# A change to a kernel

A Trainium2 kernel in Tile for eight cores. Each change is traced through the code before it is run; then its result is given, and at the end why.

## The inputs

From the reference program:

~~~python
kernel_name = 'mk_rec_standalone_d1_rec_r8_5ce131'
_drawn_inputs = setup_float32
def setup_float32(seed: int=0):
    np.random.seed(seed)
    _w = jnp.asarray
    def _rec_inputs():
        import jax
        import jax.numpy as jnp
        _rk = jax.random.key(0)
        r_inputs = -0.00171016 + 1.00035 * jax.random.normal(jax.random.fold_in(_rk, 1), (512, 40, 32), jnp.float32)
        return r_inputs
    r_inputs = _rec_inputs()
    def _L0_rec_setup():
        import jax, jax.numpy as jnp
        import numpy as np
        B, F0, K = (256, 40, 32)
        CIN_SIZE = [200, 200]
        def _cin(inputs, params):
            Bb, F0_, Kk = inputs.shape
            res = inputs
            outs = []
            for wq, wk, wv, cw in params:
                x0_wk = inputs * wk
                x0_wv = inputs * wv
                xi_wq = res * wq
                phi = jnp.einsum('bfk,bgk->bkfg', x0_wk, xi_wq)
                alpha = jax.nn.softmax(phi, axis=2)
                x = alpha * jnp.transpose(x0_wv, (0, 2, 1))[:, :, :, None]
                x = x.reshape(Bb, Kk, -1)
                out = jnp.einsum('bkc,cj->bjk', x, cw[0])
                outs.append(out)
                res = out
            cat = jnp.concatenate(outs, axis=1)
            return cat.sum(axis=-1)
        key = jax.random.key(0)
        ks = jax.random.split(key, 1 + 4 * len(CIN_SIZE))
        field_num = [F0] + CIN_SIZE
        d = {'inputs': jax.random.normal(ks[0], (B, F0, K), dtype=jnp.float32)}
        for i in range(len(CIN_SIZE)):
            d[f'wq{i}'] = jax.random.normal(ks[1 + 4 * i], (1, field_num[i], K), dtype=jnp.float32) * 0.05
            d[f'wk{i}'] = jax.random.normal(ks[2 + 4 * i], (1, F0, K), dtype=jnp.float32) * 0.05
            d[f'wv{i}'] = jax.random.normal(ks[3 + 4 * i], (1, F0, K), dtype=jnp.float32) * 0.05
            lim = (6.0 / (F0 * field_num[i] + field_num[i + 1])) ** 0.5
            d[f'cw{i}'] = jax.random.uniform(ks[4 + 4 * i], (1, F0 * field_num[i], field_num[i + 1]), minval=-lim, maxval=lim, dtype=jnp.float32)
        return d
    _L0_rec_all = _L0_rec_setup()
    _L0_rec_in = {k: v for k, v in _L0_rec_all.items() if k in ('wq0', 'wk0', 'wv0', 'cw0', 'wq1', 'wk1', 'wv1', 'cw1')}
    del _L0_rec_all
    return {'r_inputs': r_inputs, 'L0_rec_wq0': _L0_rec_in['wq0'], 'L0_rec_wk0': _L0_rec_in['wk0'], 'L0_rec_wv0': _L0_rec_in['wv0'], 'L0_rec_cw0': _L0_rec_in['cw0'], 'L0_rec_wq1': _L0_rec_in['wq1'], 'L0_rec_wk1': _L0_rec_in['wk1'], 'L0_rec_wv1': _L0_rec_in['wv1'], 'L0_rec_cw1': _L0_rec_in['cw1']}
def setup_float32(seed=0):
    import zlib
    import numpy as np
    out = dict(_drawn_inputs(seed))
    spreads = {}
    factors = {'L0_rec_wq0': 8.0, 'L0_rec_wk0': 8.0, 'L0_rec_wq1': 64.0, 'L0_rec_wk1': 64.0}
    for name, (base, spread) in spreads.items():
        noise = np.random.default_rng([zlib.crc32(name.encode()), seed]).standard_normal(out[name].shape)
        drawn = base * np.exp(spread * noise) if base else spread * noise
        out[name] = jnp.asarray(drawn.astype(out[name].dtype))
    for name, factor in factors.items():
        out[name] = (out[name] * factor).astype(out[name].dtype)
    return out
def setup_inputs():
    return {k: jnp.asarray(v).astype(jnp.bfloat16) for k, v in setup_float32(0).items()}
~~~

## The kernel

This version passes the check below. Parts that the changes do not touch are left out, as marked.

~~~python
import numpy as np
import concourse.bass as bass
import concourse.tile as tile
from concourse import mybir
BF = mybir.dt.bfloat16
F32 = mybir.dt.float32
AF = mybir.ActivationFunctionType
OP = mybir.AluOpType
AX = mybir.AxisListType
def input_shard_spec():
    return {"r_inputs": (("core_a", "core_b", "hbm"), None, None)}
def _consts():
# ... lines 13 to 26 left out
    for b2 in range(2):
# ... lines 28 to 49 left out
def kernel(tc, ins, outs):
# ... lines 51 to 53 left out
    V, S, T, G = nc.vector, nc.scalar, nc.tensor, nc.gpsimd
    Q = nc.sync
# ... lines 56 to 60 left out
    def v(t, off, *dims, p0=0, pn=None):
        base = t[:]
        ps, pc = base.ap[0]
        pn = pc - p0 if pn is None else pn
        return bass.AP(base.tensor, base.offset + p0 * ps + off, [[ps, pn]] + [list(q) for q in dims])
# ... lines 66 to 68 left out
    with contextlib.ExitStack() as es:
        P = lambda name, bufs, **kw: es.enter_context(tc.tile_pool(name=name, bufs=bufs, **kw))
# ... lines 71 to 75 left out
        big = P("big", 3, space=bass.MemoryType.PSUM)
        pa = P("pa", 1, space=bass.MemoryType.PSUM)
        pb = P("pb", 1, space=bass.MemoryType.PSUM)
        def bankA():
            return pa.tile([128, 512], F32, name="pa")
        def bankB():
            return pb.tile([128, 512], F32, name="pb")
        def bankL2():
            return big.tile([128, 2, 512], F32, name="big")
        def bankL():
            t = big.tile([128, 2, 512], F32, name="big")
            return t[:, 0, :]
        S.preload_act_table_set("natural_log_exp_and_others")
        ct = cp.tile([128, ctab.shape[1]], BF, name="ct")
# ... lines 90 to 95 left out
        def C(n, p0=0, pn=128):
            o, w = cn[n]
            return ct[p0:p0 + pn, o:o + w]
# ... lines 99 to 101 left out
        def F(n, j=0, w=1):
            o, _ = fn[n]
            return ft[:, o + j:o + j + w]
        Q.dma_start(out=xn[:, 0:8, :], in_=d(x, 0, [32, 80], [2560, 8], [1, 32]))
        S.dma_start(out=wn[0:40, 2, :], in_=ins["L0_rec_wv0"][0, :, :])
        Q.dma_start(out=ct[:, 0:NC1], in_=ctab_d[:, 0:NC1])
        S.dma_start(out=wn[40:80, 2, :], in_=ins["L0_rec_wv0"][0, :, :])
        Q.dma_start(out=wn[0:40, 0, :], in_=ins["L0_rec_wk0"][0, :, :])
        S.dma_start(out=ft[:], in_=ftab_d[:])
        Q.dma_start(out=wn[0:40, 1, :], in_=ins["L0_rec_wq0"][0, :, :])
        S.dma_start(out=wn[0:40, 3, :], in_=ins["L0_rec_wk1"][0, :, :])
        Q.dma_start(out=ct[:, NC1:NC2], in_=ctab_d[:, NC1:NC2])
        S.dma_start(out=wqn[:], in_=d(ins["L0_rec_wq1"], 0, [32, 100], [3200, 2], [1, 32]))
        S.dma_start(out=wn[0:40, 4, :], in_=ins["L0_rec_wv1"][0, :, :])
# ... lines 116 to 152 left out
        def weights0():
# ... lines 154 to 156 left out
            for i in range(4):
                kh, b2 = divmod(i, 2)
# ... lines 159 to 169 left out
        def weights2():
# ... lines 171 to 174 left out
            for i in range(4):
                kh, b2 = divmod(i, 2)
                T.matmul(wis[32 * i:32 * i + 32, 0:40], lhsT=v(wd, kh * 128, [1, 32]),
                         rhs=C("I", 0, 40)[:, 0:40], start=True, stop=True, skip_group_check=True)
            V.tensor_scalar(wks[:, 1, :], wis[:, 0:40], F("sgn"), None, OP.mult)
            wps = bankB()
            for kh in range(2):
                T.matmul(wps[:, kh * 40:kh * 40 + 40], lhsT=v(wd, (2 + kh) * 128, [1, 128]),
                         rhs=C("I", 0, 40)[:, 0:40], start=True, stop=True)
            wv1m = cp.tile([128, 2, 2, 2, 40], BF, name="wv1m")
            for g in range(2):
                V.tensor_tensor(wv1m[:, g], v(wps, 0, [40, 2], [0, 2], [1, 40]), CB("m8", [0, 2], [0, 2], [1, 40]), OP.mult)
            wt.update(wv1m=wv1m)
        def weights1():
            wqd = hp.tile([100, 2, 2, 16, 8], BF, name="wqd", tag="qq", bufs=2)
            V.tensor_copy(v(wqd, 0, [128, 4], [8, 16], [1, 8]), v(wqn, 0, [16, 4], [1, 16], [0, 8]))
            wqp = bankB()
            for gh in range(2):
                for kh in range(2):
                    T.matmul(wqp[:, kh * 200 + gh * 100:kh * 200 + gh * 100 + 100], lhsT=v(wqd, (gh * 2 + kh) * 128, [1, 128]),
                             rhs=C("I", 0, 100)[:, 0:100], start=True, stop=True)
            wq1r = cp.tile([128, 400], BF, name="wq1r")
            V.tensor_copy(wq1r[:], wqp[:, 0:400])
            wt["wq1r"] = wq1r
        st = {}
        hi = tc.high_priority
        def vload(h0, n):
            for h in range(h0, h0 + n):
                vn = hp.tile([80, 2, 16, 8], BF, name="vn")
                V.tensor_tensor(v(vn, 0, [128, 2], [1, 8], [8, 16]), v(xn, h * 256, [16, 2], [32, 8], [1, 16]),
                                v(wn, 64, [16, 2], [0, 8], [1, 16]), OP.mult)
                Q.dma_start(out=d(Vd, h * 20480, [128, 80], [10240, 2], [1, 128]), in_=vn[:])
            for c in range(4):
                Q.dma_start(out=d(Wd, c * 24576 + h0 * 1536, [384, n * 4], [6144, 4], [1, 384]),
                            in_=d(Vd, h0 * 20480 + C0[c] * 128, [5120, n * 4], [1280, 4], [1, 384]))
        def vread(h):
            vxa = hp.tile([128, 4, 10, 128], BF, name="vxa", bufs=1)
            for i in range(4):
                Q.dma_start(out=v(vxa, i * 1280, [1, 1280]), in_=d(Vd, h * 20480 + i * 5120, [1280, 4], [0, 32], [1, 1280]))
            vxb = hp.tile([128, 4, 384], BF, name="vxb", bufs=1)
            Q.dma_start(out=v(vxb, 0, [1, 1536]), in_=d(Wd, h * 1536, [6144, 16], [0, 8], [1, 1536]))
            st["vx", h] = vxa, vxb
        def preheat(n):
            L = bankL2()
            for u in range(n):
                T.matmul(L[:, u % 2, 0:400], lhsT=C("I"), rhs=ct[:, 0:400], start=True, stop=True, skip_group_check=True)
        def prep(h, first=False, steady=False):
# ... lines 222 to 228 stand in the diff
                for i in range(4):
                    kh, b2 = divmod(i, 2)
                    T.matmul(xi[32 * i:32 * i + 32, g * 40:g * 40 + 40], lhsT=v(xd, (g * 2 + kh) * 128, [1, 32]),
                             rhs=C("I", 0, 80)[:, b2 * 40:b2 * 40 + 40], start=True, stop=True, skip_group_check=True)
            xr = hp.tile([128, 32, 40], BF, name="xr", bufs=4)
            q0 = hp.tile([128, 32, 40], BF, name="q0", bufs=1)
            a0s = hp.tile([128, 8, 40], BF, name="a0s", bufs=1)
            a1d = hp.tile([128, 8, 40, 2], BF, name="a1d", bufs=4)
            def amake(l):
                tmp = hp.tile([128, 8, 40], F32, name="atmp", bufs=1)
                V.tensor_tensor(tmp[:], v(xi, 0, [40, 8], [1, 40]), v(wks, l * 40, [0, 8], [1, 40]), OP.mult)
                mx = hp.tile([128, 8], F32, name="amx", bufs=2)
                V.tensor_reduce(mx[:], tmp[:], AX.X, OP.max)
                if l == 0:
                    V.tensor_tensor(a0s[:], tmp[:], v(mx, 0, [1, 8], [0, 40]), OP.subtract)
                else:
                    V.tensor_tensor(a1d[:], v(tmp, 0, [40, 8], [1, 40], [0, 2]), v(mx, 0, [1, 8], [0, 40], [0, 2]), OP.subtract)
            amake(0)
# ... lines 247 to 252 stand in the diff
                    kh, b2 = divmod(i, 2)
                    T.matmul(L[:, w // 8, w % 8 * 40:w % 8 * 40 + 40], lhsT=v(xd, (g * 2 + kh) * 128, [1, 128]),
                             rhs=C("I", 0, 80)[:, b2 * 40:b2 * 40 + 40], start=True, stop=True, skip_group_check=True)
                S.copy(v(xr, u * 640, [320, 2], [1, 320]), v(L, 0, [512, 2], [1, 320]))
                V.tensor_tensor(v(q0, u * 640, [160, 4], [1, 160]), v(xr, u * 640, [160, 4], [1, 160]),
                                v(wq0s, 0, [0, 4], [1, 160]), OP.mult)
            for fj in range(4):
                V.tensor_scalar(v(qbb, fj * 8, [32, 32], [1, 8]), v(q0, 32, [40, 32], [1, 8]),
                                F("mfj", fj), 0.0, OP.mult, OP.max)
# ... lines 262 to 270 stand in the diff
                    T.matmul(ab[32 * fj:32 * fj + 32, i * 80:i * 80 + 80], lhsT=C("I")[:, 32 * i:32 * i + 32],
                             rhs=v(a0s, fj * 10, [40, 8], [1, 10]), start=True, stop=True, skip_group_check=True)
            aB = hp.tile([128, 8, 4, 10], BF, name="aB", bufs=1)
            with hi():
                V.tensor_copy(v(aB, 0, [10, 4], [40, 8], [1, 10]), v(ab, 0, [80, 4], [10, 8], [1, 10]))
            st["xr", h], st["a1d", h] = xr, a1d
            st["e0", h] = (ep.tile([128, 4, 10, 128], BF, name="e0a", bufs=2), ep.tile([128, 4, 3, 128], BF, name="e0b", bufs=2))
            for hh in range(2):
                V.tensor_tensor(v(dB, hh * 2560, [160, 16], [10, 16], [1, 10]), v(aB, hh * 160, [10, 16], [0, 16], [1, 10]),
# ... lines 280 to 286 stand in the diff
        def l0unit(h, hh, u):
            e0a, e0b = st["e0", h]
            L = big.tile([128, 2, 512], F32, name="big")
            if u < 4:
                i = u
                for j in range(2):
                    for w in range(2):
                        blk = (hh * 4 + j * 2 + w) * 4 + i
                        for fj in range(4):
                            T.matmul(v(L, j * 512 + w, [32, 10], [2, 16], p0=32 * fj, pn=32),
                                     lhsT=v(qn, blk * 40, [1, 32], p0=32 * fj, pn=32),
                                     rhs=v(dB, blk * 160, [1, 10], [10, 16], p0=32 * fj, pn=32),
                                     start=True, stop=True, skip_group_check=True)
                S.activation(v(e0a, i * 1280 + hh * 4, [2, 2], [8, 160], [1, 2]), v(L, 0, [512, 2], [2, 160], [1, 2]), AF.Exp)
            else:
                for i in range(4):
                    for g in range(4):
                        blk = (hh * 4 + g) * 4 + i
                        for c in range(4):
                            T.matmul(v(L, i * 256 + g, [64, 3], [4, 16], p0=32 * c, pn=32), lhsT=v(qbb, blk * 32, [1, 32]),
                                     rhs=v(dB, blk * 160 + C0[c], [1, 3], [10, 16]), start=True, stop=True, skip_group_check=True)
                S.activation(v(e0b, hh * 4, [384, 4], [8, 48], [1, 4]), v(L, 0, [256, 4], [4, 48], [1, 4]), AF.Exp)
        def l0rest(h, first=False):
# ... lines 310 to 312 left out
            def norm(i):
                V.tensor_tensor(e0a[:, i], e0a[:, i], v(r0, i * 128, [0, 10], [1, 128]), OP.mult)
                V.tensor_tensor(e0a[:, i], e0a[:, i], vxa[:, i], OP.mult)
            def normb():
                V.tensor_tensor(e0b[:], e0b[:], v(r0, 512, [128, 4], [0, 3], [1, 128]), OP.mult)
                V.tensor_tensor(e0b[:], e0b[:], v(vxb, 0, [384, 4], [1, 384]), OP.mult)
            def inv(sp, o, n):
                S.activation(v(sp, 0, [1, n]), v(sp, 0, [1, n]), AF.Ln)
                S.activation(v(r0, o, [1, n]), v(sp, 0, [1, n]), AF.Exp, scale=-1.0)
            def sumb(sp):
                for f in range(3):
                    T.matmul(v(sp, 0, [1, 512]), lhsT=C("SC" if f < 2 else "SB"), rhs=v(e0b, f * 128, [384, 4], [1, 128]),
                             start=(f == 0), stop=(f == 2), skip_group_check=True)
            o0 = hp.tile([128, 4, 200], BF, name="o0", bufs=1)
            qs = hp.tile([128, 4, 2, 200], BF, name="qs", bufs=1)
            Os = {}
            def contract(n0, n1):
                for nn in range(n0, n1):
                    i, n = divmod(nn, 13)
                    i2, w = divmod(i, 2)
                    if n == 0 and w == 0 and not first:
                        Os[i2] = bankB()
                    O = Os[i2]
                    l, r = (e0a[:, i, n, :], cw0a[:, n, :]) if n < 10 else (e0b[:, i, n - 10, :], cw0b[:, n - 10, :])
                    T.matmul(v(O, w * 200, [1, 200]), lhsT=l, rhs=r, start=(n == 0), stop=(n == 12), skip_group_check=True)
                    if n == 12 and w == 1:
                        qq = hp.tile([128, 2, 200], BF, name="qq", bufs=2)
# ... lines 340 to 346 stand in the diff
                            V.tensor_scalar(v(qs, i2 * 800, [400, 2], [1, 200]), qq[:], 0.0, None, OP.max)
# ... lines 348 to 353 stand in the diff
                for u in us[:4]:
                    l0unit(*u)
                sp = bankA()
                sumb(sp)
                inv(sp, 512, 512)
                normb()
                wq1r = wt["wq1r"]
                for i in range(4):
                    sp = (bankB, bankA)[i % 2]()
                    for f in range(10):
                        T.matmul(sp[:, 0:128], lhsT=C("SA"), rhs=e0a[:, i, f, :], start=(f == 0), stop=(f == 9))
                    inv(sp, i * 128, 128)
                    with hi():
                        norm(i)
                    if i == 2:
                        OL = bankL2()
                        Os[0], Os[1] = OL[:, 0, :], OL[:, 1, :]
                        contract(0, 13)
                    for u in us[4 + 2 * i:6 + 2 * i]:
# ... lines 373 to 425 stand in the diff
            with hi():
                V.tensor_copy(mine[32 * h:32 * h + 16, 0:200], pp[32 * h:32 * h + 16, 0:200])
        def l1pre(q):
# ... lines 429 to 438 stand in the diff
            def lmm(o, g, i, f5):
                T.matmul(o, lhsT=v(d1, g * 640 + f5 * 128, [1, 128], p0=32 * i, pn=32),
                         rhs=v(q1, (ql * 2 + g) * 200, [1, 200], p0=32 * i, pn=32), start=True, stop=True, skip_group_check=True)
            Ls = [bankL2() for _ in range(2)]
            for f in range(2 if gs is None else 1):
                for i in range(4):
                    g, f5 = (n // 2, n % 2 * 2 + f) if n < 4 else (f if gs is None else gs, 4)
                    lmm(Ls[i // 2][:, i % 2, f * 200:f * 200 + 200], g, i, f5)
            for j in range(2):
                if n < 4:
                    S.activation(v(e1, n // 2 * 4000 + j * 2000 + n % 2 * 400, [1000, 2], [1, 400]),
                                 v(Ls[j], 0, [512, 2], [1, 400]), AF.Exp)
                elif gs is None:
                    S.activation(v(e1, j * 2000 + 800, [1000, 2], [4000, 2], [1, 200]),
                                 v(Ls[j], 0, [512, 2], [200, 2], [1, 200]), AF.Exp)
# ... lines 454 to 462 stand in the diff
                        T.matmul(sp[32 * t:32 * t + 32, 0:200], lhsT=C(f"dK{b2}"),
                                 rhs=v(e1, (t * 2 + b2) * 1000 + f5 * 200, [1, 200]),
                                 start=(f5 == 0 and b2 == 0), stop=(f5 == 4 and b2 == 1), skip_group_check=True)
            st["tsp", g] = sp
        def tailR(g):
            sp = st["tsp", g]
            S.activation(sp[64 * g:64 * g + 64, 0:200], sp[64 * g:64 * g + 64, 0:200], AF.Ln)
# ... lines 470 to 473 left out
            S.activation(r1[64 * g:64 * g + 64, :], sp[64 * g:64 * g + 64, 0:200], AF.Exp, scale=-1.0)
            L = bankL2()
            for b in range(4):
                T.matmul(L[:, b // 2, b % 2 * 200:b % 2 * 200 + 200], lhsT=C(f"R{b}", 64 * g, 64), rhs=r1[64 * g:64 * g + 64, :],
                         start=True, stop=True, skip_group_check=True)
            S.copy(v(rr, g * 800, [400, 2], [1, 400]), v(L, 0, [512, 2], [1, 400]))
        def tailN(g):
            e1, rr = st["e1", 15], st["trr"]
            for t in (2 * g, 2 * g + 1):
                V.tensor_tensor(v(e1, t * 2000, [1000, 2], [200, 5], [1, 200]), v(e1, t * 2000, [1000, 2], [200, 5], [1, 200]),
                                v(rr, t * 400, [200, 2], [0, 5], [1, 200]), OP.mult)
        def tailK(g):
            e1, vs = st["e1", 15], vsel[1]
            xa, xb = st["xa"]
            kp = (bankA, bankB)[g]()
            for part in range(2):
                fr = range(4) if part == 0 else (4,)
                for kh in range(2):
                    for f5 in fr:
                        for b in (2 * g, 2 * g + 1):
                            blk = b // 2 * 4 + kh * 2 + b % 2
                            T.matmul(kp[32 * b:32 * b + 32, part * 200:part * 200 + 200],
                                     lhsT=v(vs, blk * 192 + (160 if part else f5 * 32), [1, 32]),
                                     rhs=v(e1, blk * 1000 + f5 * 200, [1, 200]),
                                     start=(f5 == fr[0] and kh == 0), stop=(f5 == fr[-1] and kh == 1), skip_group_check=True)
            xs = qp.tile([128, 2, 200], BF, name="xs")
            with hi():
                V.tensor_copy(xs[64 * g:64 * g + 64], kp[64 * g:64 * g + 64, 0:400].rearrange("p (a b) -> p a b", a=2))
            for b in (2 * g, 2 * g + 1):
# ... lines 503 to 518 stand in the diff
            r1 = qp.tile([128, 200], BF, name="r1")
            S.activation(r1[:], sp[:, 0:200], AF.Exp, scale=-1.0)
            Q.dma_start(out=d(Rd[q], 0, [200, 8], [1600, 16], [1, 200]), in_=r1[:])
            rr = qp.tile([128, 8, 200], BF, name="rr")
            Q.dma_start(out=v(rr, 0, [1, 1600]), in_=d(Rd[q], 0, [0, 8], [1600, 16], [1, 1600]))
            st["rr", q] = rr
        def l1norm(q):
            h, ql = divmod(q, 4)
            e1, rr, vs = st["e1", q], st["rr", q], vsel[q % 2]
            V.tensor_tensor(v(vs, 0, [192, 8], [40, 5], [1, 8]), v(st["xr", h], ql * 320, [40, 8], [8, 5], [1, 8]),
                            v(wt["wv1m"], 0, [40, 8], [8, 5], [1, 8]), OP.mult)
# ... lines 530 to 552 stand in the diff
            for a in range(2):
                Q.dma_start(out=d(Xd[h], ql * 4 * 12800 + a * 6400, [12800, 4], [1, 6400]), in_=xs[:, a, :])
        def finload(h, nb):
            xa = hp.tile([128, 16, 50], BF, name="xa", bufs=1)
            xb = hp.tile([80, 16, 20], BF, name="xb", bufs=1)
            Q.dma_start(out=v(xa, 0, [50, nb], [1, 50]), in_=d(Xd[h], 0, [50, 128], [12800, nb], [1, 50]))
            Q.dma_start(out=v(xb, 0, [20, nb], [1, 20]), in_=d(Xd[h], 6400, [20, 80], [12800, nb], [1, 20]))
            st["xa"] = xa, xb
# ... lines 561 to 569 stand in the diff
                T.matmul(fp[32 * i:32 * i + 32, 0:200], lhsT=C("Z"), rhs=cw1a[:, 0, :], start=True, stop=False, skip_group_check=True)
            seq = [[("a", c) for c in range(50) if c % 4 == i] + [("b", c) for c in range(20) if c % 4 == i] for i in range(4)]
            for n in range(max(len(s) for s in seq)):
                for i in range(4):
                    if n >= len(seq[i]):
                        continue
                    ty, c = seq[i][n]
                    if ty == "a":
                        lhsT, rhs = v(xa, c, [50, 16]), cw1a[:, c, :]
                    else:
# ... lines 580 to 594 stand in the diff
            with hi():
                if h < 3:
# ... lines 597 to 621 stand in the diff
        def units(h):
            return [(h, hh, u) for hh in range(2) for u in range(5)]
        g0 = prep(0, True)
        next(g0)
        vload(0, 1)
        vread(0)
        weights0()
        cwload(st["vx", 0][0][:, 0, 0, 0:1])
        next(g0)
        next(g0)
# ... lines 632 to 634 left out
        r0g = l0rest(0, True)
        next(r0g)
        g1 = prep(1)
        next(g1)
        next(g1)
        next(r0g)
        l1pre(0)
# ... lines 642 to 652 stand in the diff
                G.tensor_copy(cw1a[:, n * 10, 0:1], st["d1", n + 1][:, 0, 0, 0:1])
                G.dma_start(out=v(cw1a, n * 2000, [1, 2000]), in_=d(cw1, n * 2000, [10000, 128], [1, 2000]))
                yield
# ... lines 656 to 722 stand in the diff
            tailN(0)
            tailK(0)
            tailN(1)
            tailK(1)
            run(fin(3))
        every2 = hp.tile([16, 8, 200], BF, name="every2", tag="qs", bufs=1)
        every = hp.tile([128, 8, 400], BF, name="every", tag="vxa", bufs=1)
        with tc.collective(replica_groups=[list(range(8))], shared_outs=[every[:]], sems=1) as cc:
            (recv,) = cc.sems
            cc.remote_dma_broadcast_einops(every[:], mine[:], remote_sem=recv, repeat="R p f -> S p R f")
            cc.wait_inc(recv, 16, acquire=[every[:]])
        with tc.collective(replica_groups=[list(range(8))], shared_outs=[every2[:]], sems=1) as cc:
            (recv,) = cc.sems
            cc.remote_dma_broadcast_einops(every2[:], mine2[:], remote_sem=recv, repeat="R p f -> S p R f")
            cc.wait_inc(recv, 16, acquire=[every2[:]])
        for h in range(4):
            n = 400 if h < 3 else 200
            Q.dma_start(out=d(out, h * 16 * 400, [400, 16], [64 * 400, 8], [1, n]),
                        in_=v(every, 0, [400, 8], [1, n], p0=32 * h, pn=16))
        Q.dma_start(out=d(out, 48 * 400 + 200, [400, 16], [64 * 400, 8], [1, 200]), in_=every2[:])
~~~

## The check

Each version is built for the chip and then run in the instruction-level simulator with its race detector on. The run must end, and the outputs must be finite and agree with the reference within bounds. A version can fail by a data race, a semaphore race, a deadlock, NaN or inf, wrong values, a read of memory that it has not written, or a refusal by the build. The simulator fills memory that was never written with NaN and refuses most reads of bytes that still belong to an earlier tile. Tile gives a tile its slot at its first write; tiles of one tag take their slots in the order in which the code first writes them, while other ready work may be reordered; a deadlock over slots is found when the kernel is built.

## Change 1, to the kernel above

~~~diff
--- before.py
+++ after.py
@@ -222,7 +222,7 @@
             xd = hp.tile([80, 8, 2, 8, 16], BF, name="xd", tag="xd", bufs=1)
             with hi():
                 V.tensor_copy(v(xd, 0, [128, 16], [16, 8], [1, 16]), v(xn, h * 256, [16, 16], [0, 8], [1, 16]))
-            yield 1
+            yield 0.8, 1.5
             wks, wq0s = wt["wks"], wt["wq0s"]
             xi = bankB() if steady else bankA()
             for g in range(8):
@@ -247,6 +247,8 @@
             if not first:
                 amake(1)
             for u in range(2):
+                if steady:
+                    yield 0.5, 0, 0.6
                 L = big.tile([128, 2, 512], F32, name="big")
                 for w in range(16):
                     g, i = divmod(u * 16 + w, 4)
@@ -262,9 +264,7 @@
             V.tensor_scalar(v(qn, 0, [1, 1280]), v(q0, 0, [1, 1280]), 0.0, None, OP.max)
             if first:
                 preheat(10)
-            yield 0
-            yield 0
-            yield 1
+            yield 0.3, 3.5
             ab = bankB() if steady or first else bankA()
             for i in range(4):
                 for fj in range(4):
@@ -280,7 +280,7 @@
                                 CB("mkk", [0, 16], [10, 16], [1, 10]), OP.mult)
             if first:
                 preheat(8)
-            yield 0
+            yield 0, 4.0
             if first:
                 amake(1)
             st["p", h] = True
@@ -340,7 +340,7 @@
                         with hi():
                             V.tensor_copy(o0[:, 2 * i2:2 * i2 + 2, :], v(O, 0, [200, 2], [1, 200]))
                             V.tensor_tensor(qq[:], o0[:, 2 * i2:2 * i2 + 2, :], v(wq1r, i2 * 200, [0, 2], [1, 200]), OP.mult)
-                        if first:
+                        if h < 2:
                             Os["q", i2] = qq
                             continue
                         with hi():
@@ -348,6 +348,13 @@
                             V.tensor_scalar(v(qs, i2 * 800 + 200, [400, 2], [1, 200]), qq[:], -1.0, 0.0, OP.mult, OP.max)
                         Q.dma_start(out=d(Qd[h], i2 * 102400, [200, 128], [25600, 4], [1, 200]), in_=v(qs, i2 * 800, [200, 4], [1, 200]))
                         Q.dma_start(out=v(q1, 0, [1, 1600], p0=64 * i2, pn=64), in_=d(Qd[h], i2 * 102400, [1600, 64], [1, 1600]))
+            def qsel(gp):
+                L = bankL2()
+                for g4 in range(4):
+                    for i in range(4):
+                        T.matmul(L[32 * i:32 * i + 32, g4 // 2, g4 % 2 * 200:g4 % 2 * 200 + 200], lhsT=C(f"Q{gp * 4 + g4}"),
+                                 rhs=Os["q", i // 2][:, i % 2, :], start=True, stop=True, skip_group_check=True)
+                S.activation(v(q1, gp * 800, [400, 2], [1, 400]), v(L, 0, [512, 2], [1, 400]), AF.Relu)
             st["q1", h] = q1 = hp.tile([128, 8, 200], BF, name="q1")
             if first:
                 us = [(h, hh, u) for u in (4, 0, 1, 2, 3) for hh in range(2)]
@@ -373,53 +380,50 @@
                         l0unit(*u)
                     if i == 2:
                         contract(13, 26)
-                yield 1
+                yield 0, 0
                 contract(26, 52)
-                for gp in range(2):
-                    L = bankL2()
-                    for g4 in range(4):
-                        for i in range(4):
-                            T.matmul(L[32 * i:32 * i + 32, g4 // 2, g4 % 2 * 200:g4 % 2 * 200 + 200], lhsT=C(f"Q{gp * 4 + g4}"),
-                                     rhs=Os["q", i // 2][:, i % 2, :], start=True, stop=True, skip_group_check=True)
-                    S.activation(v(q1, gp * 800, [400, 2], [1, 400]), v(L, 0, [512, 2], [1, 400]), AF.Relu)
-                yield 1
+                qsel(0)
+                qsel(1)
+                yield 0, 0
             else:
                 wq1r = wt["wq1r"]
                 sp = bankB()
                 for f in range(10):
+                    if f and f % 2 == 0:
+                        yield 0.55, 0
                     T.matmul(sp[:], lhsT=C("SA"), rhs=v(e0a, f * 128, [1280, 4], [1, 128]), start=(f == 0), stop=(f == 9))
-                    if f in (2, 5):
-                        yield 1
-                yield 0
+                yield 0, 0.3
                 inv(sp, 0, 512)
+                M["act"] += 1.1
                 norm(0)
-                yield 1
+                yield 0.7, 1.3
                 sp = bankB()
                 sumb(sp)
-                yield 0
+                yield 0, 0.3
                 inv(sp, 512, 512)
+                M["act"] += 1.1
                 normb()
                 norm(1)
-                yield 0
+                yield 0, 1.0
                 norm(2)
-                yield 1
-                contract(0, 9)
-                yield 1
-                contract(9, 18)
                 norm(3)
-                yield 1
-                contract(18, 26)
-                yield 0
-                yield 1
-                contract(26, 35)
-                yield 1
-                contract(35, 44)
-                yield 1
-                contract(44, 52)
+                yield 0.6, 4.0
+                for n in range(0, 52, 5 if h else 52):
+                    n1 = min(n + 5, 52)
+                    for a, b in ((n, min(n1, 26)), (max(n, 26), n1)):
+                        if a < b:
+                            if a == 26:
+                                yield 0.6, 1.2
+                            contract(a, b)
+                    if n1 < 52:
+                        yield 0.6, 0
+                if h < 2:
+                    yield 0.6, 1.5, 0.75
+                    qsel(0)
+                    yield 0.6, 0, 0.75
+                    qsel(1)
                 st["r", h] = True
-                yield 0
-                yield 0
-                yield 1
+                yield 0.3, 1.5
             pp = bankB()
             for i in range(4):
                 T.matmul(pp[32 * h:32 * h + 16, 0:200], lhsT=C(f"sb{i % 2}"), rhs=o0[:, i, :], start=(i == 0), stop=(i == 3))
@@ -429,10 +433,23 @@
             h, ql = divmod(q, 4)
             a1d, xr = st["a1d", h], st["xr", h]
             d1 = qp.tile([128, 2, 40, 16], BF, name="d1")
-            V.tensor_tensor(v(d1, 0, [16, 80], [2, 8], [1, 2]), v(a1d, ql * 160, [2, 80], [0, 8], [1, 2]),
+            G.tensor_tensor(v(d1, 0, [16, 80], [2, 8], [1, 2]), v(a1d, ql * 160, [2, 80], [0, 8], [1, 2]),
                             CB("mk16", [0, 80], [2, 8], [1, 2]), OP.mult)
             st["d1", q] = d1
             st["e1", q] = ep.tile([128, 2, 4, 5, 200], BF, name="e1", bufs=3)
+        def l1half(q, f5, j):
+            h, ql = divmod(q, 4)
+            q1, d1, e1 = st["q1", h], st["d1", q], st["e1", q]
+            L = bankL2()
+            for g in range(2):
+                for i in (2 * j, 2 * j + 1):
+                    T.matmul(L[:, i % 2, g * 200:g * 200 + 200], lhsT=v(d1, g * 640 + f5 * 128, [1, 128], p0=32 * i, pn=32),
+                             rhs=v(q1, (ql * 2 + g) * 200, [1, 200], p0=32 * i, pn=32), start=True, stop=True, skip_group_check=True)
+            S.activation(v(e1, j * 2000 + f5 * 200, [1000, 2], [4000, 2], [1, 200]),
+                         v(L, 0, [512, 2], [200, 2], [1, 200]), AF.Exp)
+            useb(0.3, 0.75)
+            if j == 1:
+                st["x", q, f5] = M["act"]
         def l1pair(q, n, gs=None):
             h, ql = divmod(q, 4)
             q1, d1, e1 = st["q1", h], st["d1", q], st["e1", q]
@@ -454,9 +471,10 @@
                 else:
                     S.activation(v(e1, gs * 4000 + j * 2000 + 800, [1000, 2], [1, 200]),
                                  v(Ls[j], 0, [512, 2], [1, 200]), AF.Exp)
+                useb(0.25, 0.75 if gs is None else 0.5)
         def tailS(g):
             e1 = st["e1", 15]
-            sp = (bankA, bankB)[g]()
+            sp = (bankA, bankL)[g]()
             for f5 in range(5):
                 for b2 in range(2):
                     for t in (2 * g, 2 * g + 1):
@@ -503,16 +521,16 @@
                 eng = (Q, S)[b % 2]
                 eng.dma_start(out=v(xa, (12 + b) * 50, [1, 50]), in_=v(xs, 0, [50, 4], [1, 50], p0=32 * b, pn=32))
                 eng.dma_start(out=v(xb, (12 + b) * 20, [1, 20]), in_=v(xs, 200, [20, 10], [1, 20], p0=32 * b, pn=8))
-        def l1S(q):
+        def l1S(q, f5):
             e1 = st["e1", q]
-            sp = pa.tile([128, 512], F32, name="pa")
-            for f5 in range(5):
-                for b2 in range(2):
-                    for t in range(4):
-                        T.matmul(sp[32 * t:32 * t + 32, 0:200], lhsT=C(f"dK{b2}"),
-                                 rhs=v(e1, (t * 2 + b2) * 1000 + f5 * 200, [1, 200]),
-                                 start=(f5 == 0 and b2 == 0), stop=(f5 == 4 and b2 == 1), skip_group_check=True)
-            st["sp", q] = sp
+            if f5 == 0:
+                st["sp", q] = pa.tile([128, 512], F32, name="pa")
+            sp = st["sp", q]
+            for b2 in range(2):
+                for t in range(4):
+                    T.matmul(sp[32 * t:32 * t + 32, 0:200], lhsT=C(f"dK{b2}"),
+                             rhs=v(e1, (t * 2 + b2) * 1000 + f5 * 200, [1, 200]),
+                             start=(f5 == 0 and b2 == 0), stop=(f5 == 4 and b2 == 1), skip_group_check=True)
         def l1r(q):
             sp = st["sp", q]
             S.activation(sp[:, 0:200], sp[:, 0:200], AF.Ln)
@@ -530,23 +548,21 @@
             for t in range(4):
                 V.tensor_tensor(v(e1, t * 2000, [1000, 2], [200, 5], [1, 200]), v(e1, t * 2000, [1000, 2], [200, 5], [1, 200]),
                                 v(rr, t * 400, [200, 2], [0, 5], [1, 200]), OP.mult)
-        def l1k(q):
+        def l1k(q, f5):
             h, ql = divmod(q, 4)
             e1, vs = st["e1", q], vsel[q % 2]
-            kp = pa.tile([128, 512], F32, name="pa")
-            for f5 in range(4):
-                for kh in range(2):
-                    for b in range(4):
-                        blk = b // 2 * 4 + kh * 2 + b % 2
-                        T.matmul(kp[32 * b:32 * b + 32, 0:200], lhsT=v(vs, blk * 192 + f5 * 32, [1, 32]),
-                                 rhs=v(e1, blk * 1000 + f5 * 200, [1, 200]),
-                                 start=(f5 == 0 and kh == 0), stop=(f5 == 3 and kh == 1), skip_group_check=True)
+            if f5 == 0:
+                st["kp"] = pa.tile([128, 512], F32, name="pa")
+            kp = st["kp"]
+            o = 200 if f5 == 4 else 0
             for kh in range(2):
                 for b in range(4):
                     blk = b // 2 * 4 + kh * 2 + b % 2
-                    T.matmul(kp[32 * b:32 * b + 32, 200:400], lhsT=v(vs, blk * 192 + 160, [1, 32]),
-                             rhs=v(e1, blk * 1000 + 800, [1, 200]),
-                             start=(kh == 0), stop=(kh == 1), skip_group_check=True)
+                    T.matmul(kp[32 * b:32 * b + 32, o:o + 200], lhsT=v(vs, blk * 192 + (160 if f5 == 4 else f5 * 32), [1, 32]),
+                             rhs=v(e1, blk * 1000 + f5 * 200, [1, 200]),
+                             start=(f5 in (0, 4) and kh == 0), stop=(f5 >= 3 and kh == 1), skip_group_check=True)
+            if f5 < 4:
+                return
             xs = qp.tile([128, 2, 200], BF, name="xs")
             with hi():
                 V.tensor_copy(xs[:], kp[:, 0:400].rearrange("p (a b) -> p a b", a=2))
@@ -561,9 +577,7 @@
         def fin(h):
             if h < 3:
                 finload(h, 16)
-                for _ in range(4):
-                    yield 0
-                yield 1
+                yield 0.9, 9.0
             xa, xb = st["xa"]
             fp = bankB()
             for i in range(4):
@@ -580,15 +594,13 @@
                         lhsT, rhs = v(xb, c, [20, 16]), cw1b[:, c, :]
                     T.matmul(fp[32 * i:32 * i + 16, 0:200], lhsT=lhsT, rhs=rhs, start=False, stop=(n == len(seq[i]) - 1),
                              skip_group_check=True)
-                if n in (6, 12):
-                    yield 1
-            yield 0
+                if n % 3 == 2:
+                    yield 0.6, 0
             fs = hp.tile([128, 200], F32, name="fs", bufs=1)
             with hi():
                 V.tensor_copy(fs[:], fp[:, 0:200])
             if h < 3:
-                yield 0
-                yield 1
+                yield 0.4, 1.2
             f2 = bankB()
             o = 32 * h if h < 3 else 0
             T.matmul(f2[o:o + 16, 0:200], lhsT=F("sC", 0, 16), rhs=fs[:], start=True, stop=True)
@@ -597,25 +609,81 @@
                     V.tensor_copy(mine[o:o + 16, 200:400], f2[o:o + 16, 0:200])
                 else:
                     V.tensor_copy(mine2[:], f2[0:16, 0:200])
-        B = []
-        WAIT = 4
-        def warm(n=2):
-            t = bankB()
-            for _ in range(n):
-                T.matmul(t[:, 0:400], lhsT=C("I"), rhs=ct[:, 0:400], start=True, stop=True)
-        pend = {"w": 1}
-        def bstep(light=False):
+        B, U, A = [], [], []
+        M = {"pe": 0.0, "act": 0.0, "big": [0.0] * 3, "bt": 0.0, "bc": (0, 0, 0), "skip": 0}
+        def useb(pe, act):
+            M["pe"] = max(M["pe"], M["big"][-3]) + pe
+            M["act"] = max(M["act"], M["pe"] + 0.15) + act
+            M["big"].append(M["act"])
+        def bstep():
+            pe, _, act = M["bc"]
+            n = len(M["big"])
+            M["pe"] = max(M["pe"], M["bt"])
+            if act:
+                useb(pe, act)
+            else:
+                M["pe"] += pe
             while B:
-                if light and pend["w"]:
-                    return
                 try:
-                    pend["w"] = next(B[0])
+                    c = next(B[0])
+                    M["bc"] = (c[0], c[1], c[2] if len(c) > 2 else 0)
+                    M["bt"] = M["pe"] + c[1]
                     return
                 except StopIteration:
                     B.pop(0)
-                    pend["w"] = 1
-            if not light:
-                warm()
+                    M["bc"] = (0.5, 0, 0)
+                    M["bt"] = M["pe"]
+                    return
+        def chain():
+            def r(q):
+                l1r(q)
+                M["act"] += 0.6
+                st["tr", q] = M["pe"]
+            def k(q, f5):
+                l1k(q, f5)
+                if f5 == 4:
+                    st["K", q] = M["pe"]
+            for q in range(15):
+                for f5 in range(5):
+                    yield 0.4, lambda: max(st.get(("x", q, f5), 1e9), st.get(("K", q - 2), 0) + (1.2 if q > 1 else 0)), lambda: l1S(q, f5)
+                yield 0, lambda: M["pe"], lambda: r(q)
+                if q > 0:
+                    yield 0, lambda: st["tr", q - 1] + NORM, lambda: l1norm(q - 1)
+                    for f5 in range(5):
+                        yield 0.4, lambda: max(st["tr", q] + 1.0, st["tr", q - 1] + KS), lambda: k(q - 1, f5)
+        NORM, KS, TOL = 6.0, 12.0, 0.2
+        ch = chain()
+        def astep():
+            c, t, do = A[0]
+            M["pe"] = max(M["pe"], min(t(), 1e8)) + c
+            do()
+            A[0] = next(ch, None)
+            if A[0] is None:
+                A.pop()
+        def late():
+            for h in range(1, 4):
+                if ("r", h) not in st:
+                    todo = 14 if ("u", h) in st else 22 if ("p", h) in st else 32
+                    return todo - ((4 * h - st["q"]) * 11 - (10 if h > 1 else 2))
+            return -99
+        def fill():
+            forced = 0
+            while True:
+                slack = M["act"] - M["pe"] - 0.3
+                if A and A[0][1]() <= M["pe"] + 0.05:
+                    if A[0][0] > slack + TOL and M["skip"] < 2:
+                        M["skip"] += 1
+                        return
+                    M["skip"] = 0
+                    astep()
+                elif B and M["bt"] <= M["pe"] + 0.05:
+                    if M["bc"][0] > slack + TOL:
+                        if late() < 0 or forced:
+                            return
+                        forced = 1
+                    bstep()
+                else:
+                    return
         def run(g):
             for _ in g:
                 pass
@@ -642,11 +710,18 @@
         run(g1)
         run(r0g)
         vload(1, 3)
+        vread(1)
+        for u in units(1):
+            l0unit(*u)
+        r1g = l0rest(1)
+        for _ in range(8):
+            next(r1g)
+        st["u", 1] = st["u0", 1] = True
         def after(h, g, load=False):
             if load:
                 vread(h)
             while ("u", h) not in st:
-                yield 0
+                yield 0, 0.4
             yield from g
         def loadw():
             for n in range(5):
@@ -656,67 +731,59 @@
             G.tensor_copy(cw1b[:, 0, 0:1], st["d1", 6][0:80, 0, 0, 0:1])
             G.dma_start(out=v(cw1b, 0, [1, 4000]), in_=d(cw1, 32 * 40000, [4000, 80], [1, 4000]))
         lw = loadw()
-        def rest(h):
-            yield from l0rest(h)
         mine2 = cp.tile([16, 200], BF, name="mine2")
-        B.extend([after(1, rest(1), True), prep(2, steady=True), after(2, prep(3, steady=True)), after(2, rest(2), True), after(3, rest(3), True)])
+        B.extend([prep(2, steady=True), r1g, after(2, prep(3, steady=True)), after(2, l0rest(2), True), after(3, l0rest(3), True)])
         B.extend([fin(0), fin(1)])
+        A.append(next(ch))
         us = []
         with tc.manual_schedule(engines={mybir.EngineType.PE, mybir.EngineType.Activation}):
             for q in range(16):
+                st["q"] = q
                 while q % 4 == 0 and q and ("r", q // 4) not in st:
                     bstep()
+                while q > 2 and ("K", q - 3) not in st:
+                    astep()
                 if q:
                     l1pre(q)
                 if 1 <= q < 7:
                     next(lw, None)
+                if q == 14:
+                    B.append(fin(2))
                 for s in range(5):
-                    if q < 15:
-                        l1pair(q, s)
-                    elif s == 2:
-                        l1pair(q, 4, 0)
-                    else:
-                        l1pair(q, (0, 1, 0, 2, 3)[s])
-                    if s == 0 and q > 0:
-                        l1S(q - 1)
-                        if q > 1:
-                            l1norm(q - 2)
-                        bstep(True)
-                    elif s == 3 and q > 1:
-                        l1k(q - 2)
-                        bstep(True)
-                    elif q < 15:
-                        bstep()
-                        if q in (1, 2, 3):
-                            bstep()
-                    if s == 1 and q > 0:
-                        l1r(q - 1)
-                    if q == 15 and s == 3:
-                        tailS(0)
-                    if us:
-                        for _ in range(2):
+                    for j in range(2):
+                        if q < 15:
+                            l1half(q, s, j)
+                        elif j == 0:
+                            if s == 3:
+                                while ("K", 13) not in st:
+                                    astep()
+                            if s == 2:
+                                l1pair(q, 4, 0)
+                            else:
+                                l1pair(q, (0, 1, 0, 2, 3)[s])
+                            if s == 3:
+                                tailS(0)
+                        fill()
+                        if us:
                             hu = us[0][0]
                             l0unit(*us.pop(0))
+                            useb(0.8 if us and us[0][2] == 0 else 0.5, 0.6)
                             if not us:
                                 st["u", hu] = True
-                        if not us or not st.get("nob"):
-                            bstep()
-                    for h in (1, 2, 3):
-                        if ("p", h) in st and ("u0", h) not in st and not us:
-                            st["p", h] += 1
-                            if st["p", h] > WAIT:
+                            fill()
+                        for h in (1, 2, 3):
+                            if ("p", h) in st and ("u0", h) not in st and not us:
                                 st["u0", h] = True
                                 us = units(h)
-                    if (q, s) == (13, 4):
-                        B.append(fin(2))
             tailR(0)
             l1pair(15, 4, 1)
-            while B:
-                bstep()
             tailS(1)
             l1norm(14)
             tailR(1)
-            l1k(14)
+            while B:
+                bstep()
+            for f5 in range(5):
+                l1k(14, f5)
             finload(3, 12)
             V.tensor_tensor(v(vsel[1], 0, [192, 8], [40, 5], [1, 8]), v(st["xr", 3], 3 * 320, [40, 8], [8, 5], [1, 8]),
                             v(wt["wv1m"], 0, [40, 8], [8, 5], [1, 8]), OP.mult)
~~~

### Trace

1. Hunks in order, without judgement.
 - prep: yields become tuples and their number changes. A steady yield is added before each `L = big.tile`.
 - contract: `if h < 2` keeps qq for h=1, and qsel becomes a function on bankL2.
 - l0rest, steady branch: new yields, contract in pieces of 5, qsel for h=1.
 - l1pre: d1 is made by G instead of V.
 - l1half: new, one big tile per (q, f5, j).
 - l1pair and l0unit: model costs only. tailS(1): bankB becomes bankL.
 - l1S and l1k: split per f5, with the pa tile held in st.
 - fin: yields only.
 - Driver: warm removed, model M, chain, astep, fill. vread(1), units(1) and eight steps of r1g come before the manual block. B is reordered. The tail moves `while B`.

2. prep yields. `first` formerly had five yields and now has three: after xd, after qn (`yield 0.3, 3.5`), after dB (`yield 0, 4.0`). The printed code calls `next(g0)` three times. The third used to stop between two adjacent yields; now it passes ab, aB and dB and stops before `amake(1)`. That needs wks[:, 1] from weights2, which must sit in lines 632 to 634, left out. Could amake(1) run early? It lies behind the third yield, so only a fourth resume reaches it. For g1, two nexts stop after qn, as before.

3. l0rest(1) is parked after eight nexts. Does it hold the single pb slot while prep(2), now ahead of it in B, takes `xi = bankB()`? The printed yields are f=2,4,6,8 (four), `0, 0.3` (five), after norm(0) (six), after sumb (seven), after norm(1) (eight). The seventh would hold sp unread; at the eighth, `inv(sp, 512, 512)` has been emitted, so the second sp has its last reader. One step fewer would have parked a live tile; eight does not.

4. Other pb users. Generators in B run one at a time (`B[0]`), so an sp, O or fp held over yields meets nobody inside B. Outside B in the loop, warm is gone and tailS(1) uses bankL. tailK(1) takes bankB only after `while B`.

5. pa, one slot. The chain order is S(q,0..4), r(q), norm(q-1), k(q-1,0..4). For q=0: S0, r0. For q=1: S1, r1, norm0, K0. For q=14: S14, r14, norm13, K13. Each sp is read by l1r before kp's first write, and kp is copied to xs before the next S. tailS(0) comes at q=15, s=3, after `while ("K", 13) not in st: astep()`, which empties the chain. tailR(0) reads it before l1k(14) writes pa. No overlap.

6. Closures in chain: do the lambdas see later q, f5? astep calls t() and do() before `next(ch)`, so the generator is still suspended at that yield. `st["tr", q - 1]` for q=1 was set by r(0). Reading x before it exists returns 1e9, so fill does not take that step; forced asteps at q=3 need K0, hence x(1,*), emitted at q=1. At q=15, x(14,*) exists.

7. e1 has three slots. e1(3) takes e1(0)'s slot; `while q > 2 and ("K", q - 3) not in st: astep()` puts l1k(0) ahead of it on PE. At q=15, K12 is out. So no in-order PE or Act instruction waits for a later one over e1.

8. Accumulation in l1k. f5=0: start at kh 0, columns 0:200. f5=1,2 add. f5=3 stops at kh=1. f5=4: o=200, start at kh 0, stop at kh 1. That start clears the bits of the bank in its quadrant, per the Trainium skill's PSUM page, but columns 0:200 are finished and their data stays. The weight column 160 and e1 column 800 match the removed lines. l1S starts only at (0,0) and stops at (4,1), as before.

9. l1half, j=0: i=0,1 use row tiles 0 and 32 in banks 0 and 1; j=1: row tiles 64 and 96, again in separate banks. Each bank gets one row tile, so the skill's PSUM hazard of two row tiles in one bank is absent. The target g*4000 + j*2000 + (i%2)*1000 + f5*200 equals `j * 2000 + f5 * 200, [1000, 2], [4000, 2]`. All five f5 fill 1000 columns per block before S reads them.

10. qsel for h=1: qq has two buffers, i2=0 and 1, both live until qsel(1), and the next qq comes in l0rest(2). Arithmetic is that of h=0. q1(1) is now written by Act; with one q1 slot, it would wait for l1half(3) reads later on PE, a cycle. The hp default is left out. Neighbours state `bufs=1` explicitly, which suggests a larger default but does not prove it.

11. Contract pieces: 0..5, ..., 25..26 then 26..30, ..., 50..52. The bankB at nn=26 follows the copy of O at nn=25. All 52 are covered for h≥1.

12. prep(2) before l0rest(1): qn, qbb, dB of h=1 are consumed by `for u in units(1)`, emitted earlier. e0(2) takes e0(0)'s slot, whose l0rest(0) has run. prep(3) waits for ("u",2); units(3) need ("p",3), behind r1g, so e0(1) is finished.

13. Endless bstep at q=8? prep(3) needs ("u",2). prep(2) precedes r1, forced by q=4, and ten units go out one per (s,j), so they are gone by q=5. At q=12, r2 by q=8 implies p3; units(3) finish near q=9. Both loops end. fill returns once bt moves ahead.

14. fin(0) and fin(1) read Xd written by K3 and K7. They queue behind l0rest(3), which late() paces toward about q=11; K7 is forced at q=10, and fin(0) adds a 9.0 delay. Pacing only, but the margin is several q. fin(2) is appended at q=14 after K11 is forced.

15. G for d1: SBUF bf16 operands, three free dims, no PSUM; allowed. r(q) now precedes norm(q-1), so two rr may be live; with one slot the rr DMA would merely wait for V, which does not need it.

16. Tail: tailS(1)'s bankL is read by tailR(1) before its own L. l1norm(14) follows r(14), l1k(14) precedes finload(3, 12). Ordered.

17. Weighing: no printed line yields a certain fault. Riskiest is the parked l0rest(1) against pb, closed by `inv(sp, 512, 512)` before the eighth yield; the remaining doubts are the left-out q1 buffer count and lines 632 to 634. The forecast is a pass, with a slot deadlock the next likeliest.

Verdict before the run: it passes the check (chance of passing: 80 in 100).

### Result

The version passed the check.

## Why change 1 passed

A near version read memory that it had not written, or went out of bounds:

~~~text
concourse.bass_interp.WorkerFailure: Worker process crashed during simulation: 1 (exit code 1), 2 (exit code 1), 3 (exit code 1), 4 (exit code 1), 5 (exit code 1), 6 (exit code 1), 7 (exit code 1), 8 (exit code 1)
Worker 1 raised RuntimeError: Attempt to read data for sbuf tensor e1_1703 (id: 90) accessed memory that's uninitialized
(The other workers' errors are in this exception's `raised`, and on stderr.)
~~~

From that version to this one:

~~~diff
--- before.py
+++ after.py
@@ -449,5 +449,6 @@
                          v(L, 0, [512, 2], [200, 2], [1, 200]), AF.Exp)
             useb(0.3, 0.75)
-            st["x", q, f5] = M["act"]
+            if j == 1:
+                st["x", q, f5] = M["act"]
         def l1pair(q, n, gs=None):
             h, ql = divmod(q, 4)
~~~

The easiest place to break was the new pacing, which lets `l1S(q, f5)` be emitted while block q is still being filled. `l1half(q, f5, j)` writes e1 blocks 0, 1, 4, 5 for j=0 and 2, 3, 6, 7 for j=1, because its output is `j * 2000 + f5 * 200, [1000, 2], [4000, 2]`. `l1S` reads slice f5 of all eight blocks, `(t * 2 + b2) * 1000 + f5 * 200`. Between the two halves the driver calls `fill()`, which may call `astep()`.

The chain step is gated by `st.get(("x", q, f5), 1e9)`, and `if j == 1:` publishes that key only after the second half's Exp has been emitted. Forced asteps reach no further than S of q-2, or S(14) at q=15, which is complete.

The near version set the key at j=0 as well, so `fill()` could emit `l1S` with slice f5 of blocks 2, 3, 6, 7 unwritten. Its message names an uninitialised read of `e1_1703`, not the reader or the trip; but the one line that differs sets a key that only the gate of the `l1S` steps reads, and the later chain steps read only earlier, complete e1 tiles, so the reader is an `l1S` matmul. The rule is one of emission order: a read emitted ahead of its writer has no earlier write to depend on.

On a chip. No chip run of this version is shown, and a pass in the simulator leaves that open.

The trace in hindsight. Step 6 decided most of it: it saw that a missing x key returns 1e9, but never asked at which j the key is set. `if j == 1:` is cited nowhere, and step 17 ranked the pb slot as riskiest instead.

Step 9 is false at "All five f5 fill 1000 columns per block before S reads them": the gate is per (q, f5), and `l1S(q, f5)` needs only its 200 columns per block.

Step 2 rested on left-out lines 632 to 634, and step 10 on hp's unseen default. Step 14's pacing toward "about q=11" was an estimate. The pass settles that q1's slots do not deadlock when the kernel is built, and in the simulator that weights2's data is ready and that fin reads written Xd.

To carry over. When a consumer is moved into a build-time queue gated by a recorded key, check that the key is recorded only after the last partial write the consumer reads, with every queue call between the partial writes in view.
